# Dense features by DMA into the z buffer, paired row transposes, gathered operand for the self-pair products, and a per-block summation schedule

A Trainium2 kernel in raw Bass, reviewed for correctness before it was run.

## The reference

~~~python
import numpy as np
import jax
import jax.numpy as jnp
def _softmax(x, axis=-1):
    return jax.nn.softmax(x, axis=axis)
def _gelu(x):
    return jax.nn.gelu(x, approximate=True)
def _silu(x):
    return jax.nn.silu(x)
def _sigmoid(x):
    return jax.nn.sigmoid(x)
def _layernorm(x, axis=-1, eps=1e-05):
    m = jnp.mean(x, axis=axis, keepdims=True)
    v = jnp.var(x, axis=axis, keepdims=True)
    return (x - m) / jnp.sqrt(v + eps)
def _scatter_add(tgt, idx, src, axis=0):
    return tgt.at[idx].add(src)
def _segment_sum(src, seg, n):
    return jax.ops.segment_sum(src, seg, n)
kernel_name = 'mk_dlrm_tower_d1_rec_r8_90793b'
def setup_inputs(seed: int=0):
    np.random.seed(seed)
    _w = jnp.asarray
    def _rec_inputs():
        import jax
        import jax.numpy as jnp
        _tk = jax.random.key(seed)
        dense_ctx = jax.random.normal(jax.random.fold_in(_tk, 190), (1024, 16), jnp.float32)
        ids = jnp.stack([jax.random.randint(jax.random.fold_in(_tk, 200 + f), (1024,), 0, v, jnp.int32) for f, v in enumerate([1250, 12500, 12500, 1250, 125000, 1250, 1000, 12500, 12500, 1250, 12500, 1250, 125000, 125000, 1000, 1000, 12500, 1000, 12500, 1000, 12500, 1000, 1250, 1000, 1250, 1250, 1000, 1000, 1250, 1000, 1000, 1000])], axis=1)
        tbl_0 = 0.05 * jax.random.normal(jax.random.fold_in(_tk, 500 + 0), (1250, 64), jnp.float32)
        tbl_1 = 0.05 * jax.random.normal(jax.random.fold_in(_tk, 500 + 1), (12500, 64), jnp.float32)
        tbl_2 = 0.05 * jax.random.normal(jax.random.fold_in(_tk, 500 + 2), (12500, 64), jnp.float32)
        tbl_3 = 0.05 * jax.random.normal(jax.random.fold_in(_tk, 500 + 3), (1250, 64), jnp.float32)
        tbl_4 = 0.05 * jax.random.normal(jax.random.fold_in(_tk, 500 + 4), (125000, 64), jnp.float32)
        tbl_5 = 0.05 * jax.random.normal(jax.random.fold_in(_tk, 500 + 5), (1250, 64), jnp.float32)
        tbl_6 = 0.05 * jax.random.normal(jax.random.fold_in(_tk, 500 + 6), (1000, 64), jnp.float32)
        tbl_7 = 0.05 * jax.random.normal(jax.random.fold_in(_tk, 500 + 7), (12500, 64), jnp.float32)
        tbl_8 = 0.05 * jax.random.normal(jax.random.fold_in(_tk, 500 + 8), (12500, 64), jnp.float32)
        tbl_9 = 0.05 * jax.random.normal(jax.random.fold_in(_tk, 500 + 9), (1250, 64), jnp.float32)
        tbl_10 = 0.05 * jax.random.normal(jax.random.fold_in(_tk, 500 + 10), (12500, 64), jnp.float32)
        tbl_11 = 0.05 * jax.random.normal(jax.random.fold_in(_tk, 500 + 11), (1250, 64), jnp.float32)
        tbl_12 = 0.05 * jax.random.normal(jax.random.fold_in(_tk, 500 + 12), (125000, 64), jnp.float32)
        tbl_13 = 0.05 * jax.random.normal(jax.random.fold_in(_tk, 500 + 13), (125000, 64), jnp.float32)
        tbl_14 = 0.05 * jax.random.normal(jax.random.fold_in(_tk, 500 + 14), (1000, 64), jnp.float32)
        tbl_15 = 0.05 * jax.random.normal(jax.random.fold_in(_tk, 500 + 15), (1000, 64), jnp.float32)
        tbl_16 = 0.05 * jax.random.normal(jax.random.fold_in(_tk, 500 + 16), (12500, 64), jnp.float32)
        tbl_17 = 0.05 * jax.random.normal(jax.random.fold_in(_tk, 500 + 17), (1000, 64), jnp.float32)
        tbl_18 = 0.05 * jax.random.normal(jax.random.fold_in(_tk, 500 + 18), (12500, 64), jnp.float32)
        tbl_19 = 0.05 * jax.random.normal(jax.random.fold_in(_tk, 500 + 19), (1000, 64), jnp.float32)
        tbl_20 = 0.05 * jax.random.normal(jax.random.fold_in(_tk, 500 + 20), (12500, 64), jnp.float32)
        tbl_21 = 0.05 * jax.random.normal(jax.random.fold_in(_tk, 500 + 21), (1000, 64), jnp.float32)
        tbl_22 = 0.05 * jax.random.normal(jax.random.fold_in(_tk, 500 + 22), (1250, 64), jnp.float32)
        tbl_23 = 0.05 * jax.random.normal(jax.random.fold_in(_tk, 500 + 23), (1000, 64), jnp.float32)
        tbl_24 = 0.05 * jax.random.normal(jax.random.fold_in(_tk, 500 + 24), (1250, 64), jnp.float32)
        tbl_25 = 0.05 * jax.random.normal(jax.random.fold_in(_tk, 500 + 25), (1250, 64), jnp.float32)
        tbl_26 = 0.05 * jax.random.normal(jax.random.fold_in(_tk, 500 + 26), (1000, 64), jnp.float32)
        tbl_27 = 0.05 * jax.random.normal(jax.random.fold_in(_tk, 500 + 27), (1000, 64), jnp.float32)
        tbl_28 = 0.05 * jax.random.normal(jax.random.fold_in(_tk, 500 + 28), (1250, 64), jnp.float32)
        tbl_29 = 0.05 * jax.random.normal(jax.random.fold_in(_tk, 500 + 29), (1000, 64), jnp.float32)
        tbl_30 = 0.05 * jax.random.normal(jax.random.fold_in(_tk, 500 + 30), (1000, 64), jnp.float32)
        tbl_31 = 0.05 * jax.random.normal(jax.random.fold_in(_tk, 500 + 31), (1000, 64), jnp.float32)
        _rk = jax.random.fold_in(_tk, 7)
        W_top1 = 0.0441942 * jax.random.normal(jax.random.fold_in(_tk, 801), (512, 512), jnp.float32)
        W_top2 = 0.0441942 * jax.random.normal(jax.random.fold_in(_tk, 802), (512, 256), jnp.float32)
        W_top3 = 0.0625 * jax.random.normal(jax.random.fold_in(_tk, 803), (256, 1), jnp.float32)
        b_top1 = jnp.zeros((512,), jnp.float32)
        b_top2 = jnp.zeros((256,), jnp.float32)
        return (dense_ctx, ids, tbl_0, tbl_1, tbl_2, tbl_3, tbl_4, tbl_5, tbl_6, tbl_7, tbl_8, tbl_9, tbl_10, tbl_11, tbl_12, tbl_13, tbl_14, tbl_15, tbl_16, tbl_17, tbl_18, tbl_19, tbl_20, tbl_21, tbl_22, tbl_23, tbl_24, tbl_25, tbl_26, tbl_27, tbl_28, tbl_29, tbl_30, tbl_31, W_top1, b_top1, W_top2, b_top2, W_top3)
    dense_ctx, ids, tbl_0, tbl_1, tbl_2, tbl_3, tbl_4, tbl_5, tbl_6, tbl_7, tbl_8, tbl_9, tbl_10, tbl_11, tbl_12, tbl_13, tbl_14, tbl_15, tbl_16, tbl_17, tbl_18, tbl_19, tbl_20, tbl_21, tbl_22, tbl_23, tbl_24, tbl_25, tbl_26, tbl_27, tbl_28, tbl_29, tbl_30, tbl_31, W_top1, b_top1, W_top2, b_top2, W_top3 = _rec_inputs()
    def _L0_rec_setup():
        import jax, jax.numpy as jnp
        import numpy as np
        BATCH = 256
        NUM_FIELDS = 32
        EMBED = 64
        NPAIRS = NUM_FIELDS * (NUM_FIELDS - 1) // 2
        ROW, COL = np.triu_indices(NUM_FIELDS, k=1)
        ROW = jnp.asarray(ROW)
        COL = jnp.asarray(COL)
        key = jax.random.key(seed)
        k1, k2 = jax.random.split(key)
        emb_inputs = jax.random.normal(k1, (BATCH, NUM_FIELDS, EMBED), dtype=jnp.float32)
        fan_in = NPAIRS * EMBED
        fan_out = EMBED * EMBED
        std = float(np.sqrt(2.0 / (fan_in + fan_out)))
        kernel = jax.random.normal(k2, (EMBED, NPAIRS, EMBED), dtype=jnp.float32) * std
        return {'emb_inputs': emb_inputs, 'kernel': kernel}
    _L0_rec_all = _L0_rec_setup()
    _L0_rec_in = {k: v for k, v in _L0_rec_all.items() if k in ('kernel',)}
    del _L0_rec_all
    return {'dense_ctx': dense_ctx, 'ids': ids, 'tbl_0': tbl_0, 'tbl_1': tbl_1, 'tbl_2': tbl_2, 'tbl_3': tbl_3, 'tbl_4': tbl_4, 'tbl_5': tbl_5, 'tbl_6': tbl_6, 'tbl_7': tbl_7, 'tbl_8': tbl_8, 'tbl_9': tbl_9, 'tbl_10': tbl_10, 'tbl_11': tbl_11, 'tbl_12': tbl_12, 'tbl_13': tbl_13, 'tbl_14': tbl_14, 'tbl_15': tbl_15, 'tbl_16': tbl_16, 'tbl_17': tbl_17, 'tbl_18': tbl_18, 'tbl_19': tbl_19, 'tbl_20': tbl_20, 'tbl_21': tbl_21, 'tbl_22': tbl_22, 'tbl_23': tbl_23, 'tbl_24': tbl_24, 'tbl_25': tbl_25, 'tbl_26': tbl_26, 'tbl_27': tbl_27, 'tbl_28': tbl_28, 'tbl_29': tbl_29, 'tbl_30': tbl_30, 'tbl_31': tbl_31, 'W_top1': W_top1, 'b_top1': b_top1, 'W_top2': W_top2, 'b_top2': b_top2, 'W_top3': W_top3, 'L0_rec_kernel': _L0_rec_in['kernel']}
def reference(dense_ctx, ids, tbl_0, tbl_1, tbl_2, tbl_3, tbl_4, tbl_5, tbl_6, tbl_7, tbl_8, tbl_9, tbl_10, tbl_11, tbl_12, tbl_13, tbl_14, tbl_15, tbl_16, tbl_17, tbl_18, tbl_19, tbl_20, tbl_21, tbl_22, tbl_23, tbl_24, tbl_25, tbl_26, tbl_27, tbl_28, tbl_29, tbl_30, tbl_31, W_top1, b_top1, W_top2, b_top2, W_top3, L0_rec_kernel):
    import jax
    import jax.numpy as jnp
    def _L0_rec_ref(emb_inputs, kernel):
        import jax, jax.numpy as jnp
        import numpy as np
        BATCH = 256
        NUM_FIELDS = 32
        EMBED = 64
        NPAIRS = NUM_FIELDS * (NUM_FIELDS - 1) // 2
        ROW, COL = np.triu_indices(NUM_FIELDS, k=1)
        ROW = jnp.asarray(ROW)
        COL = jnp.asarray(COL)
        p = emb_inputs[:, ROW]
        q = emb_inputs[:, COL]
        kp = jnp.einsum('bpj,ipj->bpi', p, kernel)
        outputs = jnp.sum(kp * q, axis=-1)
        return outputs[:, None, :]
    e = jnp.stack([tbl_0[ids[:, 0]], tbl_1[ids[:, 1]], tbl_2[ids[:, 2]], tbl_3[ids[:, 3]], tbl_4[ids[:, 4]], tbl_5[ids[:, 5]], tbl_6[ids[:, 6]], tbl_7[ids[:, 7]], tbl_8[ids[:, 8]], tbl_9[ids[:, 9]], tbl_10[ids[:, 10]], tbl_11[ids[:, 11]], tbl_12[ids[:, 12]], tbl_13[ids[:, 13]], tbl_14[ids[:, 14]], tbl_15[ids[:, 15]], tbl_16[ids[:, 16]], tbl_17[ids[:, 17]], tbl_18[ids[:, 18]], tbl_19[ids[:, 19]], tbl_20[ids[:, 20]], tbl_21[ids[:, 21]], tbl_22[ids[:, 22]], tbl_23[ids[:, 23]], tbl_24[ids[:, 24]], tbl_25[ids[:, 25]], tbl_26[ids[:, 26]], tbl_27[ids[:, 27]], tbl_28[ids[:, 28]], tbl_29[ids[:, 29]], tbl_30[ids[:, 30]], tbl_31[ids[:, 31]]], axis=1)
    z = _L0_rec_ref(e, L0_rec_kernel)
    z = z.reshape(z.shape[0], -1)
    h = jnp.concatenate([z, dense_ctx], axis=1)
    h = jnp.maximum(h @ W_top1 + b_top1, 0.0)
    h = jnp.maximum(h @ W_top2 + b_top2, 0.0)
    y = h @ W_top3
    return y
_drawn_inputs = setup_inputs
def setup_inputs(seed=0):
    import zlib
    import numpy as np
    out = dict(_drawn_inputs(seed))
    spreads = {'b_top1': (0.0, 0.1), 'b_top2': (0.0, 0.1)}
    factors = {'tbl_0': 8.0,
     'tbl_1': 8.0,
     'tbl_2': 8.0,
     'tbl_3': 8.0,
     'tbl_4': 8.0,
     'tbl_5': 8.0,
     'tbl_6': 8.0,
     'tbl_7': 8.0,
     'tbl_8': 8.0,
     'tbl_9': 8.0,
     'tbl_10': 8.0,
     'tbl_11': 8.0,
     'tbl_12': 8.0,
     'tbl_13': 8.0,
     'tbl_14': 8.0,
     'tbl_15': 8.0,
     'tbl_16': 8.0,
     'tbl_17': 8.0,
     'tbl_18': 8.0,
     'tbl_19': 8.0,
     'tbl_20': 8.0,
     'tbl_21': 8.0,
     'tbl_22': 8.0,
     'tbl_23': 8.0,
     'tbl_24': 8.0,
     'tbl_25': 8.0,
     'tbl_26': 8.0,
     'tbl_27': 8.0,
     'tbl_28': 8.0,
     'tbl_29': 8.0,
     'tbl_30': 8.0,
     'tbl_31': 8.0,
     'L0_rec_kernel': 8.0}
    for name, (base, spread) in spreads.items():
        noise = np.random.default_rng([zlib.crc32(name.encode()), seed]).standard_normal(out[name].shape)
        drawn = base * np.exp(spread * noise) if base else spread * noise
        out[name] = jnp.asarray(drawn.astype(out[name].dtype))
    for name, factor in factors.items():
        out[name] = (out[name] * factor).astype(out[name].dtype)
    return out
~~~

## The kernel before

This version passed the check below.

~~~python
import numpy as np
import concourse.bass as bass
from concourse import mybir
from contextlib import ExitStack
BATCH, FIELDS, EMBED, DENSE = 1024, 32, 64, 16
PAIRS = FIELDS * (FIELDS - 1) // 2
HID1, HID2 = 512, 256
P = 128
TILES = FIELDS // 2
SIZE = 256
BLOCKS = BATCH // SIZE
SUBS = SIZE // P
DOUBLES = []
for tile in range(TILES):
    DOUBLES += [((tile, s), (tile, s + 1)) for s in range(0, tile - 1, 2)]
    if tile % 4 == 3:
        DOUBLES.append(((tile - 2, tile - 3), (tile, tile - 1)))
    if tile % 8 == 7:
        DOUBLES.append((tile, None))
ND = len(DOUBLES)
QUADS = ND // 2
SLOTS = 16
ZGROUPS = -(-QUADS // SLOTS)
ZROWS = 2 * ZGROUPS
DENSE_SLOT = QUADS % SLOTS
assert ND == 62 and ZGROUPS == 2 and 2 * 4 * 2 * (SLOTS - DENSE_SLOT) == DENSE
def self_tile(tile, bank, half, side):
    return tile - 7 + 4 * side + 2 * bank + (1 - half)
def z_row(d, bank, half, side):
    q, first = divmod(d, 2)
    return 2 * (q // SLOTS) + side, 32 * (2 * first + bank) + 2 * (q % SLOTS) + half
def dense_of(side, k):
    return 8 * side + 2 * k
def tile_of(d):
    return DOUBLES[d][0] if DOUBLES[d][1] is None else DOUBLES[d][1][0]
URING, PRING, NAT, LANES = 3, 8, 16, 8
BURST = 4
def quads_behind(n):
    return range(max(0, (n + 1) // 2 - BURST), (n + 1) // 2 - BURST // 2) if n % BURST == BURST - 1 else ()
STEPS = BLOCKS * TILES
def lane_count(i):
    return 32 * SUBS * (i // LANES + 1)
assert NAT == SUBS * LANES
K_FIRST = [min(d for d in range(ND) if tile_of(d) == tile) for tile in range(2, TILES)] + [ND]
K_AFTER_STEP = [max(0, tile - 3) for tile in range(2, TILES)]
LOOK_UP, LANDING = 1.25, 5.0
DOUBLE, TURN, TRANSPOSE, FILL = 1.3, 0.17, 0.13, 0.23
def plan():
    there = [LANDING + LOOK_UP * 2 * SUBS * (i + 1) for i in range(STEPS)]
    now, step, before, fill = 2.5, 0, [], [0] * STEPS
    for b in range(BLOCKS):
        for d in range(ND):
            here, needed = [], b * TILES + tile_of(d)
            while step < STEPS and (step <= needed or not here and (b * ND + d) % BURST == 0 and there[step] + 2 <= now):
                if there[step] > now:
                    fill[step] = int(0.8 * (there[step] - now) / FILL)
                    now = there[step]
                now += TURN + TRANSPOSE * SUBS + (0.8 if step == needed else 0)
                here.append(step)
                step += 1
            before.append(here)
            now += DOUBLE + 2 * TURN / BURST
    return before, fill
STEPS_BEFORE, FILL_BEFORE = plan()
def tower(nc, ids, tables, kern, dense, w1, b1, w2, b2, w3, out):
    f32, u32 = mybir.dt.float32, mybir.dt.uint32
    ALU, ACT = mybir.AluOpType, mybir.ActivationFunctionType
    with ExitStack() as ctx:
        def sb(name, shape, dt=f32):
            return ctx.enter_context(nc.sbuf_tensor(name, shape, dt))
        def pb(name, shape):
            return ctx.enter_context(nc.psum_tensor(name, shape, f32))
        def sem(name):
            return ctx.enter_context(nc.semaphore(name))
        k_sb = sb("k_sb", [P, ND, 2, P])
        rows = sb("rows", [P, TILES, BATCH])
        nat = sb("nat", [P, NAT, P])
        prod = sb("prod", [P, PRING, 2, 2, SIZE])
        zT = sb("zT", [P, ZROWS, BATCH])
        dense_sb = sb("dense_sb", [P, BATCH])
        w1_sb = sb("w1_sb", [P, ZROWS, HID1])
        w2_sb = sb("w2_sb", [P, HID1 // P, HID2])
        w3_sb = sb("w3_sb", [P, HID2 // P])
        b1_sb = sb("b1_sb", [P, HID1 // P])
        b2_sb = sb("b2_sb", [P, HID2 // P])
        y_sb = sb("y_sb", [P, BATCH // 4])
        ids_sb = sb("ids_sb", [P, BATCH // P * FIELDS], u32)
        ident = sb("ident", [P, P])
        sel = sb("sel", [P, 62])
        sel_dense = sb("sel_dense", [P, 2, 4, 32])
        k_flat = k_sb.rearrange("p d s n -> p (d s n)")
        def h1T(g, cols):
            return k_flat[:, g * BATCH + cols.start:g * BATCH + cols.stop]
        def h2T(g, cols):
            return k_flat[:, (4 + g) * BATCH + cols.start:(4 + g) * BATCH + cols.stop]
        u_ps = pb("u_ps", [P, URING, 2, 2, SIZE])
        t_ps = pb("t_ps", [P, SIZE])
        z_ps = pb("z_ps", [P, 2, SIZE])
        u_flat = u_ps.rearrange("p r h s n -> p (r h) (s n)")
        def h_ps(n):
            return u_flat[:, n % 6, :]
        ids_in, ident_zero, ident_ready = sem("ids_in"), sem("ident_zero"), sem("ident_ready")
        sel_zero, sel_ready = sem("sel_zero"), sem("sel_ready")
        gathered = [sem(f"gathered{s}") for s in range(LANES)]
        transposed, rows_ready = sem("transposed"), sem("rows_ready")
        k_in = [sem(f"k_in{n}") for n in range(TILES)]
        u_ready, prod_ready, summed, z_out = sem("u_ready"), sem("prod_ready"), sem("summed"), sem("z_out")
        dense_zero, dense_in, w1_in, w2_in, small_in = sem("dense_zero"), sem("dense_in"), sem("w1_in"), sem("w2_in"), sem("small_in")
        h1_ps_ready, h1_ready, h2_ps_ready, h2_ready = sem("h1_ps_ready"), sem("h1_ready"), sem("h2_ps_ready"), sem("h2_ready")
        y_ps_ready, y_ready, stored = sem("y_ps_ready"), sem("y_ready"), sem("stored")
        block = ctx.enter_context(nc.Block())
        @block.gpsimd
        def _(pool):
            nc.gpsimd.memset(ident[:], 0.0).then_inc(ident_zero, 1)
            pool.wait_ge(ident_zero, 1)
            nc.gpsimd.affine_select(out=ident[:], in_=ident[:], compare_op=ALU.not_equal, fill=1.0, base=0,
                                    pattern=[[-1, P]], channel_multiplier=1).then_inc(ident_ready, 1)
            pool.wait_ge(ids_in, 16)
            for i in range(STEPS):
                b, tile = divmod(i, TILES)
                if i >= LANES:
                    pool.wait_ge(transposed, i - LANES + 1)
                for n in range(SUBS):
                    for f in (2 * tile, 2 * tile + 1):
                        col = (b * SUBS + n) * FIELDS + f
                        pool.indirect_dma_start(
                            nat[:, i % LANES * SUBS + n, (f % 2) * EMBED:(f % 2 + 1) * EMBED], None, tables[f],
                            bass.IndirectOffsetOnAxis(ids_sb[:, col:col + 1], 0)).then_inc(gathered[i % LANES], 16)
            for n in range(STEPS - LANES, STEPS):
                pool.wait_ge(gathered[n % LANES], lane_count(n))
        @block.sync
        def _(sp):
            sp.dma_start(ids_sb[:], ids).then_inc(ids_in, 16)
            for n, (a, z) in enumerate(zip(K_FIRST, K_FIRST[1:])):
                if K_AFTER_STEP[n]:
                    sp.wait_ge(transposed, K_AFTER_STEP[n])
                sp.dma_start(k_sb[:, a:z], kern[:, a:z]).then_inc(k_in[n + 2], 16)
            sp.wait_ge(dense_zero, 1)
            sp.dma_start(dense_sb[0:DENSE, :], dense).then_inc(dense_in, 16)
            sp.dma_start(w1_sb[:], w1).then_inc(w1_in, 16)
            sp.dma_start(w2_sb[:], w2).then_inc(w2_in, 16)
            sp.dma_start(w3_sb[:], w3).then_inc(small_in, 16)
            sp.dma_start(b1_sb[:], b1).then_inc(small_in, 16)
            sp.dma_start(b2_sb[:], b2).then_inc(small_in, 16)
            sp.wait_ge(y_ready, 4)
            sp.dma_start(out.rearrange("o (k n) -> (o k) n", k=4), y_sb[0:P:32, :]).then_inc(stored, 16)
            sp.wait_ge(stored, 16)
        @block.scalar
        def _(act):
            def rows_out(i):
                b, tile = divmod(i, TILES)
                act.wait_ge(transposed, i + 1)
                nc.scalar.activation(rows[:, tile, b * SIZE:(b + 1) * SIZE], t_ps[:], ACT.Copy).then_inc(rows_ready, 1)
            def z_evacuate(b, g):
                act.wait_ge(summed, b * QUADS + min(QUADS, (g + 1) * SLOTS))
                nc.scalar.activation(zT[:, 2 * g:2 * g + 2, b * SIZE:(b + 1) * SIZE], z_ps[:], ACT.Copy).then_inc(z_out, 1)
            for n in range(BLOCKS * ND):
                for i in STEPS_BEFORE[n]:
                    rows_out(i)
                for q in quads_behind(n):
                    if q % QUADS in (SLOTS - 1, QUADS - 1):
                        z_evacuate(q // QUADS, q % QUADS // SLOTS)
            act.wait_ge(small_in, 48)
            def h1_out(n):
                m, cols = n % 4, slice(n // 4 * 512, (n // 4 + 1) * 512)
                act.wait_ge(h1_ps_ready, n + 1)
                nc.scalar.activation(h1T(m, cols), h_ps(n), ACT.Relu, bias=b1_sb[:, m:m + 1]).then_inc(h1_ready, 1)
            for n in range(3):
                h1_out(n)
            z_evacuate(BLOCKS - 1, ZGROUPS - 1)
            for n in range(3, 8):
                h1_out(n)
            for n in range(4):
                m, cols = n % 2, slice(n // 2 * 512, (n // 2 + 1) * 512)
                act.wait_ge(h2_ps_ready, n + 1)
                nc.scalar.activation(h2T(m, cols), h_ps(8 + n), ACT.Relu, bias=b2_sb[:, m:m + 1]).then_inc(h2_ready, 1)
            act.wait_ge(y_ps_ready, 1)
            for k in (0, 2):
                nc.scalar.activation(y_sb[32 * k:32 * k + 1, :], h_ps(12)[32 * k:32 * k + 1, 0:(BATCH // 4)], ACT.Copy).then_inc(y_ready, 1)
        @block.vector
        def _(dve):
            nc.vector.memset(sel[:], 0.0).then_inc(sel_zero, 1)
            nc.vector.memset(sel_dense[:], 0.0).then_inc(sel_zero, 1)
            nc.vector.memset(dense_sb[:], 0.0).then_inc(dense_zero, 1)
            dve.wait_ge(sel_zero, 2)
            nc.vector.memset(sel[0:EMBED, 30:31], 1.0).then_inc(sel_ready, 1)
            nc.vector.memset(sel[EMBED:P, 31:32], 1.0).then_inc(sel_ready, 1)
            dve.wait_ge(ident_ready, 1)
            for side in range(2):
                for k in range(4):
                    n = dense_of(side, k)
                    nc.vector.tensor_copy(sel_dense[:, side, k, 30:32], ident[:, n:n + 2]).then_inc(sel_ready, 1)
            for n in range(BLOCKS * ND):
                b, d = divmod(n, ND)
                cols = slice(b * SIZE, (b + 1) * SIZE)
                u, to = u_ps[:, n % URING], prod[:, n % PRING]
                dve.wait_ge(u_ready, n + 1)
                if n >= PRING:
                    dve.wait_ge(summed, (n - PRING) // 2 + 1)
                one, two = DOUBLES[d]
                if two is not None:
                    by = rows[:, one[1]:two[1] + 1:two[1] - one[1], cols]
                    op = nc.vector.tensor_tensor(to, u, by.unsqueeze(1).to_broadcast([P, 2, 2, SIZE]), ALU.mult)
                else:
                    for bank in range(2):
                        for half in range(2):
                            part = slice(EMBED * half, EMBED * (half + 1))
                            t = self_tile(one, bank, half, 0)
                            op = nc.vector.tensor_tensor(to[part, bank], u[part, bank], rows[part, t:t + 5:4, cols], ALU.mult)
                op.then_inc(prod_ready, 1)
            dve.wait_ge(y_ps_ready, 1)
            for k in (1, 3):
                nc.vector.tensor_copy(y_sb[32 * k:32 * k + 1, :], h_ps(12)[32 * k:32 * k + 1, 0:(BATCH // 4)]).then_inc(y_ready, 1)
        @block.tensor
        def _(pe):
            def fill(n, count):
                if count and n >= URING:
                    pe.wait_ge(prod_ready, n - URING + 1)
                for _ in range(count):
                    nc.tensor.matmul(u_ps[:, n % URING, 0, 0, 0:P], ident[:], ident[:], start=True, stop=True)
            def transpose(i):
                pe.wait_ge(gathered[i % LANES], lane_count(i))
                if i > 0:
                    pe.wait_ge(rows_ready, i)
                for s in range(SUBS):
                    op = nc.tensor.transpose(t_ps[:, s * P:(s + 1) * P], nat[:, i % LANES * SUBS + s, :], ident[:])
                op.then_inc(transposed, 1)
            def interact(n):
                b, d = divmod(n, ND)
                cols = slice(b * SIZE, (b + 1) * SIZE)
                if n >= URING:
                    pe.wait_ge(prod_ready, n - URING + 1)
                pe.wait_ge(rows_ready, b * TILES + tile_of(d) + 1)
                if b == 0 and d in K_FIRST:
                    pe.wait_ge(k_in[tile_of(d)], 16)
                for side in range(2):
                    u = u_ps[:, n % URING, :, side, :]
                    if DOUBLES[d][1] is not None:
                        tile = DOUBLES[d][side][0]
                        for h in range(2):
                            part = slice(EMBED * h, EMBED * (h + 1))
                            op = nc.tensor.matmul(u[:, h, :], k_sb[part, d, side, :], rows[part, tile, cols], start=True, stop=True)
                    else:
                        for turn in range(2):
                            for h in range(2):
                                bank, half = turn ^ h, 1 - h
                                tile = self_tile(DOUBLES[d][0], bank, half, side)
                                part, into = slice(EMBED * h, EMBED * (h + 1)), slice(EMBED * half, EMBED * (half + 1))
                                op = nc.tensor.matmul(u[into, bank, :], k_sb[part, d, side, EMBED * turn:EMBED * (turn + 1)],
                                                      rows[part, tile, cols], start=True, stop=True)
                op.then_inc(u_ready, 1)
            def add_up(quad):
                b, q = divmod(quad, QUADS)
                g, slot = divmod(q, SLOTS)
                if slot == 0 and (b, g) != (0, 0):
                    pe.wait_ge(z_out, b * ZGROUPS + g)
                if q == SLOTS:
                    if b == 0:
                        pe.wait_ge(dense_in, 16)
                    for side in range(2):
                        for k in range(4):
                            nc.tensor.matmul(z_ps[32 * k:32 * k + 32, side, :], sel_dense[:, side, k, :],
                                             dense_sb[:, b * SIZE:(b + 1) * SIZE], start=side == 0, stop=False)
                n = 2 * quad
                pe.wait_ge(prod_ready, n + 2)
                for k in range(4):
                    op = nc.tensor.matmul(z_ps[32 * k:32 * k + 32, :, :], sel[:, 30 - 2 * slot:62 - 2 * slot],
                                          prod[:, (n + k // 2) % PRING, k % 2], start=q == 0, stop=slot == SLOTS - 1 or q == QUADS - 1)
                op.then_inc(summed, 1)
            pe.wait_ge(ident_ready, 1)
            pe.wait_ge(sel_ready, 10)
            for n in range(BLOCKS * ND):
                for i in STEPS_BEFORE[n]:
                    fill(n, FILL_BEFORE[i])
                    transpose(i)
                interact(n)
                for quad in quads_behind(n):
                    add_up(quad)
            def h1_product(n):
                m, cols = n % 4, slice(n // 4 * 512, (n // 4 + 1) * 512)
                for r in range(ZROWS):
                    op = nc.tensor.matmul(h_ps(n), w1_sb[:, r, m * P:(m + 1) * P], zT[:, r, cols], start=r == 0, stop=r == ZROWS - 1)
                op.then_inc(h1_ps_ready, 1)
            pe.wait_ge(w1_in, 16)
            pe.wait_ge(z_out, (BLOCKS - 1) * ZGROUPS)
            pe.wait_ge(prod_ready, BLOCKS * ND)
            for n in range(3):
                h1_product(n)
            for quad in range(BLOCKS * QUADS - BURST // 2, BLOCKS * QUADS):
                add_up(quad)
            h1_product(3)
            pe.wait_ge(z_out, BLOCKS * ZGROUPS)
            for n in range(4, 8):
                if n >= 6:
                    pe.wait_ge(h1_ready, n - 5)
                h1_product(n)
            pe.wait_ge(w2_in, 16)
            for n in range(4):
                m, cols = n % 2, slice(n // 2 * 512, (n // 2 + 1) * 512)
                pe.wait_ge(h1_ready, max(4 * (n // 2 + 1), n + 3))
                for g in range(HID1 // P):
                    op = nc.tensor.matmul(h_ps(8 + n), w2_sb[:, g, m * P:(m + 1) * P], h1T(g, cols), start=g == 0, stop=g == HID1 // P - 1)
                op.then_inc(h2_ps_ready, 1)
            pe.wait_ge(small_in, 48)
            pe.wait_ge(h2_ready, 4)
            for g in range(HID2 // P):
                for k in range(4):
                    op = nc.tensor.matmul(h_ps(12)[32 * k:32 * k + 1, 0:(BATCH // 4)], w3_sb[:, g:g + 1], h2T(g, slice(k * (BATCH // 4), (k + 1) * (BATCH // 4))),
                                          start=g == 0, stop=g == HID2 // P - 1)
            op.then_inc(y_ps_ready, 1)
def kernel(**inputs):
    import concourse.bacc as bacc
    from concourse.bass_utils import run_bass_kernel_spmd
    nc = bacc.Bacc("TRN2", target_bir_lowering=False, num_devices=1)
    arrays = {}
    def dram(name, a):
        a = np.ascontiguousarray(a)
        arrays[name] = a
        return nc.dram_tensor(name, a.shape, mybir.dt.from_np(a.dtype), kind="ExternalInput").ap()
    k_in = np.asarray(inputs["L0_rec_kernel"])
    w1_in = np.asarray(inputs["W_top1"])
    first = [r * (2 * FIELDS - r - 1) // 2 - r - 1 for r in range(FIELDS)]
    k_rows = np.zeros((2, EMBED, ND, 2, 2, EMBED), k_in.dtype)
    w1_rows = np.zeros((ZROWS, P, HID1), w1_in.dtype)
    for d, double in enumerate(DOUBLES):
        for side in range(2):
            for bank in range(2):
                for half in range(2):
                    if double[1] is not None:
                        tile, s = double[side]
                        pair = first[2 * s + half] + 2 * tile + bank
                        k_rows[bank, :, d, side, half] = k_in[:, pair]
                    else:
                        t = self_tile(double[0], bank, half, side)
                        pair = first[2 * t] + 2 * t + 1
                        k_rows[1 - half, :, d, side, bank ^ 1 - half] = k_in[:, pair].T if half else k_in[:, pair]
                    w1_rows[z_row(d, bank, half, side)] = w1_in[pair]
    for side in range(2):
        for k in range(4):
            for j in range(2):
                w1_rows[2 * (ZGROUPS - 1) + side, 32 * k + 30 + j] = w1_in[PAIRS + dense_of(side, k) + j]
    ids = np.asarray(inputs["ids"]).reshape(BATCH // P, P, FIELDS).transpose(1, 0, 2).reshape(P, -1).view(np.uint32)
    args = [dram("ids", ids), [dram(f"tbl_{f}", np.asarray(inputs[f"tbl_{f}"])) for f in range(FIELDS)],
            dram("kern", k_rows.reshape(P, ND, 2, P)), dram("dense", np.asarray(inputs["dense_ctx"]).T),
            dram("w1", w1_rows.transpose(1, 0, 2)), dram("b1", np.asarray(inputs["b_top1"]).reshape(-1, P).T),
            dram("w2", np.asarray(inputs["W_top2"]).reshape(-1, P, HID2).transpose(1, 0, 2)),
            dram("b2", np.asarray(inputs["b_top2"]).reshape(-1, P).T),
            dram("w3", np.asarray(inputs["W_top3"]).reshape(-1, P).T)]
    out = nc.dram_tensor("out", (1, BATCH), mybir.dt.float32, kind="ExternalOutput").ap()
    tower(nc, *args, out)
    r = run_bass_kernel_spmd(nc, [arrays], core_ids=[0])
    return r.results[0]["out"].reshape(BATCH, 1)
~~~

## The change

The change removes work from the tensor and vector engines. Dense features no longer pass through selection matmuls; small DMAs write them into the two spare rows of each z quadrant after each block is evacuated. From block 1 on, tiles are transposed and evacuated two at a time through a full PSUM bank, and the four vector multiplies of a self-pair double become one multiply against a buffer that the scalar engine gathers. The summation schedule now runs per block, so the last block finishes inside the main loop and the first layer can start at once on blocks 0 and 1.

~~~diff
--- before.py
+++ after.py
@@ -32,37 +32,54 @@
 def dense_of(side, k):
     return 8 * side + 2 * k
 def tile_of(d):
     return DOUBLES[d][0] if DOUBLES[d][1] is None else DOUBLES[d][1][0]
-URING, PRING, NAT, LANES = 3, 8, 16, 8
+URING, PRING, RING = 3, 8, 8
 BURST = 4
 def quads_behind(n):
-    return range(max(0, (n + 1) // 2 - BURST), (n + 1) // 2 - BURST // 2) if n % BURST == BURST - 1 else ()
-STEPS = BLOCKS * TILES
-def lane_count(i):
-    return 32 * SUBS * (i // LANES + 1)
-assert NAT == SUBS * LANES
+    b, d = divmod(n, ND)
+    first = b * QUADS
+    if d == ND - 1:
+        return range(first + QUADS - 3, first + QUADS - (b < BLOCKS - 1))
+    if d == BURST - 1:
+        return range(max(0, first - 1), first)
+    return range(first + d // 2 - 3, first + d // 2 - 1) if d % BURST == BURST - 1 else ()
+LOOKED_UP = BLOCKS * TILES
+def lane_count(m):
+    return 32 * SUBS * (m // RING + 1)
 K_FIRST = [min(d for d in range(ND) if tile_of(d) == tile) for tile in range(2, TILES)] + [ND]
-K_AFTER_STEP = [max(0, tile - 3) for tile in range(2, TILES)]
-LOOK_UP, LANDING = 1.25, 5.0
+K_AFTER_TILE = [max(0, tile - 3) for tile in range(2, TILES)]
+START, TILE_TIME, LANDING = 3.0, 5.0, 2.4
 DOUBLE, TURN, TRANSPOSE, FILL = 1.3, 0.17, 0.13, 0.23
 def plan():
-    there = [LANDING + LOOK_UP * 2 * SUBS * (i + 1) for i in range(STEPS)]
-    now, step, before, fill = 2.5, 0, [], [0] * STEPS
+    issued, there, done = START, [], []
+    now, before, fill = 2.5, [], [0] * LOOKED_UP
+    def landed(m):
+        nonlocal issued
+        while len(there) <= m:
+            n = len(there)
+            issued = max(issued, done[n - RING] if n >= RING else 0) + TILE_TIME
+            there.append(issued + LANDING)
+        return there[m]
     for b in range(BLOCKS):
         for d in range(ND):
             here, needed = [], b * TILES + tile_of(d)
-            while step < STEPS and (step <= needed or not here and (b * ND + d) % BURST == 0 and there[step] + 2 <= now):
-                if there[step] > now:
-                    fill[step] = int(0.8 * (there[step] - now) / FILL)
-                    now = there[step]
-                now += TURN + TRANSPOSE * SUBS + (0.8 if step == needed else 0)
-                here.append(step)
-                step += 1
+            while len(done) < LOOKED_UP:
+                m = len(done)
+                count = 2 if m >= TILES and m % 2 == 0 else 1
+                if m > needed and (here or d % BURST or landed(m + count - 1) + 1 > now):
+                    break
+                last = landed(m + count - 1)
+                if last > now:
+                    fill[m] = int(0.8 * (last - now) / FILL)
+                    now = last
+                now += TURN + TRANSPOSE * SUBS * count + (0.8 if m + count > needed else 0)
+                here.append((m, count))
+                done.extend([now] * count)
             before.append(here)
             now += DOUBLE + 2 * TURN / BURST
     return before, fill
-STEPS_BEFORE, FILL_BEFORE = plan()
+TILES_BEFORE, FILL_BEFORE = plan()
 def tower(nc, ids, tables, kern, dense, w1, b1, w2, b2, w3, out):
     f32, u32 = mybir.dt.float32, mybir.dt.uint32
     ALU, ACT = mybir.AluOpType, mybir.ActivationFunctionType
     with ExitStack() as ctx:
@@ -73,12 +90,12 @@
         def sem(name):
             return ctx.enter_context(nc.semaphore(name))
         k_sb = sb("k_sb", [P, ND, 2, P])
         rows = sb("rows", [P, TILES, BATCH])
-        nat = sb("nat", [P, NAT, P])
+        nat = sb("nat", [P, RING, SUBS, P])
         prod = sb("prod", [P, PRING, 2, 2, SIZE])
         zT = sb("zT", [P, ZROWS, BATCH])
-        dense_sb = sb("dense_sb", [P, BATCH])
+        by_self = sb("by_self", [P, 2, 2, SIZE])
         w1_sb = sb("w1_sb", [P, ZROWS, HID1])
         w2_sb = sb("w2_sb", [P, HID1 // P, HID2])
         w3_sb = sb("w3_sb", [P, HID2 // P])
         b1_sb = sb("b1_sb", [P, HID1 // P])
@@ -86,27 +103,26 @@
         y_sb = sb("y_sb", [P, BATCH // 4])
         ids_sb = sb("ids_sb", [P, BATCH // P * FIELDS], u32)
         ident = sb("ident", [P, P])
         sel = sb("sel", [P, 62])
-        sel_dense = sb("sel_dense", [P, 2, 4, 32])
         k_flat = k_sb.rearrange("p d s n -> p (d s n)")
         def h1T(g, cols):
             return k_flat[:, g * BATCH + cols.start:g * BATCH + cols.stop]
         def h2T(g, cols):
             return k_flat[:, (4 + g) * BATCH + cols.start:(4 + g) * BATCH + cols.stop]
         u_ps = pb("u_ps", [P, URING, 2, 2, SIZE])
-        t_ps = pb("t_ps", [P, SIZE])
+        t_ps = pb("t_ps", [P, 2, SUBS, P])
         z_ps = pb("z_ps", [P, 2, SIZE])
         u_flat = u_ps.rearrange("p r h s n -> p (r h) (s n)")
         def h_ps(n):
             return u_flat[:, n % 6, :]
         ids_in, ident_zero, ident_ready = sem("ids_in"), sem("ident_zero"), sem("ident_ready")
         sel_zero, sel_ready = sem("sel_zero"), sem("sel_ready")
-        gathered = [sem(f"gathered{s}") for s in range(LANES)]
-        transposed, rows_ready = sem("transposed"), sem("rows_ready")
+        gathered = [sem(f"gathered{s}") for s in range(RING)]
+        transposed, rows_ready, by_self_ready = sem("transposed"), sem("rows_ready"), sem("by_self_ready")
         k_in = [sem(f"k_in{n}") for n in range(TILES)]
         u_ready, prod_ready, summed, z_out = sem("u_ready"), sem("prod_ready"), sem("summed"), sem("z_out")
-        dense_zero, dense_in, w1_in, w2_in, small_in = sem("dense_zero"), sem("dense_in"), sem("w1_in"), sem("w2_in"), sem("small_in")
+        dense_in, w1_in, w2_in, small_in = sem("dense_in"), sem("w1_in"), sem("w2_in"), sem("small_in")
         h1_ps_ready, h1_ready, h2_ps_ready, h2_ready = sem("h1_ps_ready"), sem("h1_ready"), sem("h2_ps_ready"), sem("h2_ready")
         y_ps_ready, y_ready, stored = sem("y_ps_ready"), sem("y_ready"), sem("stored")
         block = ctx.enter_context(nc.Block())
         @block.gpsimd
@@ -115,61 +131,76 @@
             pool.wait_ge(ident_zero, 1)
             nc.gpsimd.affine_select(out=ident[:], in_=ident[:], compare_op=ALU.not_equal, fill=1.0, base=0,
                                     pattern=[[-1, P]], channel_multiplier=1).then_inc(ident_ready, 1)
             pool.wait_ge(ids_in, 16)
-            for i in range(STEPS):
-                b, tile = divmod(i, TILES)
-                if i >= LANES:
-                    pool.wait_ge(transposed, i - LANES + 1)
+            for m in range(LOOKED_UP):
+                b, tile = divmod(m, TILES)
+                if m >= RING:
+                    pool.wait_ge(transposed, m - RING + 1)
                 for n in range(SUBS):
-                    for f in (2 * tile, 2 * tile + 1):
+                    for h in range(2):
+                        f = 2 * tile + h
                         col = (b * SUBS + n) * FIELDS + f
                         pool.indirect_dma_start(
-                            nat[:, i % LANES * SUBS + n, (f % 2) * EMBED:(f % 2 + 1) * EMBED], None, tables[f],
-                            bass.IndirectOffsetOnAxis(ids_sb[:, col:col + 1], 0)).then_inc(gathered[i % LANES], 16)
-            for n in range(STEPS - LANES, STEPS):
-                pool.wait_ge(gathered[n % LANES], lane_count(n))
+                            nat[:, m % RING, n, h * EMBED:(h + 1) * EMBED], None, tables[f],
+                            bass.IndirectOffsetOnAxis(ids_sb[:, col:col + 1], 0)).then_inc(gathered[m % RING], 16)
+            for m in range(LOOKED_UP - RING, LOOKED_UP):
+                pool.wait_ge(gathered[m % RING], lane_count(m))
         @block.sync
         def _(sp):
             sp.dma_start(ids_sb[:], ids).then_inc(ids_in, 16)
             for n, (a, z) in enumerate(zip(K_FIRST, K_FIRST[1:])):
-                if K_AFTER_STEP[n]:
-                    sp.wait_ge(transposed, K_AFTER_STEP[n])
+                if K_AFTER_TILE[n]:
+                    sp.wait_ge(transposed, K_AFTER_TILE[n])
                 sp.dma_start(k_sb[:, a:z], kern[:, a:z]).then_inc(k_in[n + 2], 16)
-            sp.wait_ge(dense_zero, 1)
-            sp.dma_start(dense_sb[0:DENSE, :], dense).then_inc(dense_in, 16)
             sp.dma_start(w1_sb[:], w1).then_inc(w1_in, 16)
             sp.dma_start(w2_sb[:], w2).then_inc(w2_in, 16)
             sp.dma_start(w3_sb[:], w3).then_inc(small_in, 16)
             sp.dma_start(b1_sb[:], b1).then_inc(small_in, 16)
             sp.dma_start(b2_sb[:], b2).then_inc(small_in, 16)
+            for b in range(BLOCKS):
+                sp.wait_ge(z_out, (b + 1) * ZGROUPS)
+                cols = slice(b * SIZE, (b + 1) * SIZE)
+                for k in range(4):
+                    row = 32 * k + 2 * DENSE_SLOT
+                    sp.dma_start(zT[row:row + 2, ZROWS - 2:ZROWS, cols], dense[k, :, :, cols]).then_inc(dense_in, 16)
             sp.wait_ge(y_ready, 4)
             sp.dma_start(out.rearrange("o (k n) -> (o k) n", k=4), y_sb[0:P:32, :]).then_inc(stored, 16)
             sp.wait_ge(stored, 16)
         @block.scalar
         def _(act):
-            def rows_out(i):
-                b, tile = divmod(i, TILES)
-                act.wait_ge(transposed, i + 1)
-                nc.scalar.activation(rows[:, tile, b * SIZE:(b + 1) * SIZE], t_ps[:], ACT.Copy).then_inc(rows_ready, 1)
+            def rows_out(m, count):
+                b, tile = divmod(m, TILES)
+                act.wait_ge(transposed, m + count)
+                nc.scalar.activation(rows[:, tile:tile + count, b * SIZE:(b + 1) * SIZE],
+                                     t_ps[:, 0:count].rearrange("p t n c -> p t (n c)"), ACT.Copy).then_inc(rows_ready, count)
+            def gather_by_self(b, tile):
+                n = b * ND + DOUBLES.index((tile, None))
+                act.wait_ge(rows_ready, b * TILES + tile + 1)
+                if n > DOUBLES.index((TILES // 2 - 1, None)):
+                    act.wait_ge(prod_ready, max(m for m in range(n) if DOUBLES[m % ND][1] is None) + 1)
+                flat = by_self.rearrange("p s b n -> p (s b) n")
+                for half in range(2):
+                    part, t = slice(EMBED * half, EMBED * (half + 1)), self_tile(tile, 0, half, 0)
+                    nc.scalar.activation(flat[part], rows[part, t:t + 7:2, b * SIZE:(b + 1) * SIZE], ACT.Copy).then_inc(by_self_ready, 1)
             def z_evacuate(b, g):
                 act.wait_ge(summed, b * QUADS + min(QUADS, (g + 1) * SLOTS))
                 nc.scalar.activation(zT[:, 2 * g:2 * g + 2, b * SIZE:(b + 1) * SIZE], z_ps[:], ACT.Copy).then_inc(z_out, 1)
             for n in range(BLOCKS * ND):
-                for i in STEPS_BEFORE[n]:
-                    rows_out(i)
+                for m, count in TILES_BEFORE[n]:
+                    rows_out(m, count)
+                b, d = divmod(n + 3, ND)
+                if b < BLOCKS and DOUBLES[d][1] is None:
+                    gather_by_self(b, DOUBLES[d][0])
                 for q in quads_behind(n):
                     if q % QUADS in (SLOTS - 1, QUADS - 1):
                         z_evacuate(q // QUADS, q % QUADS // SLOTS)
             act.wait_ge(small_in, 48)
             def h1_out(n):
                 m, cols = n % 4, slice(n // 4 * 512, (n // 4 + 1) * 512)
                 act.wait_ge(h1_ps_ready, n + 1)
                 nc.scalar.activation(h1T(m, cols), h_ps(n), ACT.Relu, bias=b1_sb[:, m:m + 1]).then_inc(h1_ready, 1)
-            for n in range(3):
-                h1_out(n)
-            z_evacuate(BLOCKS - 1, ZGROUPS - 1)
-            for n in range(3, 8):
+            for n in range(8):
                 h1_out(n)
             for n in range(4):
                 m, cols = n % 2, slice(n // 2 * 512, (n // 2 + 1) * 512)
                 act.wait_ge(h2_ps_ready, n + 1)
@@ -179,18 +210,11 @@
                 nc.scalar.activation(y_sb[32 * k:32 * k + 1, :], h_ps(12)[32 * k:32 * k + 1, 0:(BATCH // 4)], ACT.Copy).then_inc(y_ready, 1)
         @block.vector
         def _(dve):
             nc.vector.memset(sel[:], 0.0).then_inc(sel_zero, 1)
-            nc.vector.memset(sel_dense[:], 0.0).then_inc(sel_zero, 1)
-            nc.vector.memset(dense_sb[:], 0.0).then_inc(dense_zero, 1)
-            dve.wait_ge(sel_zero, 2)
+            dve.wait_ge(sel_zero, 1)
             nc.vector.memset(sel[0:EMBED, 30:31], 1.0).then_inc(sel_ready, 1)
             nc.vector.memset(sel[EMBED:P, 31:32], 1.0).then_inc(sel_ready, 1)
-            dve.wait_ge(ident_ready, 1)
-            for side in range(2):
-                for k in range(4):
-                    n = dense_of(side, k)
-                    nc.vector.tensor_copy(sel_dense[:, side, k, 30:32], ident[:, n:n + 2]).then_inc(sel_ready, 1)
             for n in range(BLOCKS * ND):
                 b, d = divmod(n, ND)
                 cols = slice(b * SIZE, (b + 1) * SIZE)
                 u, to = u_ps[:, n % URING], prod[:, n % PRING]
@@ -201,13 +225,10 @@
                 if two is not None:
                     by = rows[:, one[1]:two[1] + 1:two[1] - one[1], cols]
                     op = nc.vector.tensor_tensor(to, u, by.unsqueeze(1).to_broadcast([P, 2, 2, SIZE]), ALU.mult)
                 else:
-                    for bank in range(2):
-                        for half in range(2):
-                            part = slice(EMBED * half, EMBED * (half + 1))
-                            t = self_tile(one, bank, half, 0)
-                            op = nc.vector.tensor_tensor(to[part, bank], u[part, bank], rows[part, t:t + 5:4, cols], ALU.mult)
+                    dve.wait_ge(by_self_ready, 2 * sum(DOUBLES[m % ND][1] is None for m in range(n + 1)))
+                    op = nc.vector.tensor_tensor(to, u, by_self.rearrange("p s b n -> p b s n"), ALU.mult)
                 op.then_inc(prod_ready, 1)
             dve.wait_ge(y_ps_ready, 1)
             for k in (1, 3):
                 nc.vector.tensor_copy(y_sb[32 * k:32 * k + 1, :], h_ps(12)[32 * k:32 * k + 1, 0:(BATCH // 4)]).then_inc(y_ready, 1)
@@ -217,15 +238,17 @@
                 if count and n >= URING:
                     pe.wait_ge(prod_ready, n - URING + 1)
                 for _ in range(count):
                     nc.tensor.matmul(u_ps[:, n % URING, 0, 0, 0:P], ident[:], ident[:], start=True, stop=True)
-            def transpose(i):
-                pe.wait_ge(gathered[i % LANES], lane_count(i))
-                if i > 0:
-                    pe.wait_ge(rows_ready, i)
-                for s in range(SUBS):
-                    op = nc.tensor.transpose(t_ps[:, s * P:(s + 1) * P], nat[:, i % LANES * SUBS + s, :], ident[:])
-                op.then_inc(transposed, 1)
+            def transpose(m, count):
+                for t in range(m, m + count):
+                    pe.wait_ge(gathered[t % RING], lane_count(t))
+                if m > 0:
+                    pe.wait_ge(rows_ready, m)
+                for t in range(count):
+                    for s in range(SUBS):
+                        op = nc.tensor.transpose(t_ps[:, t, s, :], nat[:, (m + t) % RING, s, :], ident[:])
+                op.then_inc(transposed, count)
             def interact(n):
                 b, d = divmod(n, ND)
                 cols = slice(b * SIZE, (b + 1) * SIZE)
                 if n >= URING:
@@ -253,27 +276,20 @@
                 b, q = divmod(quad, QUADS)
                 g, slot = divmod(q, SLOTS)
                 if slot == 0 and (b, g) != (0, 0):
                     pe.wait_ge(z_out, b * ZGROUPS + g)
-                if q == SLOTS:
-                    if b == 0:
-                        pe.wait_ge(dense_in, 16)
-                    for side in range(2):
-                        for k in range(4):
-                            nc.tensor.matmul(z_ps[32 * k:32 * k + 32, side, :], sel_dense[:, side, k, :],
-                                             dense_sb[:, b * SIZE:(b + 1) * SIZE], start=side == 0, stop=False)
                 n = 2 * quad
                 pe.wait_ge(prod_ready, n + 2)
                 for k in range(4):
                     op = nc.tensor.matmul(z_ps[32 * k:32 * k + 32, :, :], sel[:, 30 - 2 * slot:62 - 2 * slot],
-                                          prod[:, (n + k // 2) % PRING, k % 2], start=q == 0, stop=slot == SLOTS - 1 or q == QUADS - 1)
+                                          prod[:, (n + k // 2) % PRING, k % 2], start=slot == 0, stop=slot == SLOTS - 1 or q == QUADS - 1)
                 op.then_inc(summed, 1)
             pe.wait_ge(ident_ready, 1)
-            pe.wait_ge(sel_ready, 10)
+            pe.wait_ge(sel_ready, 2)
             for n in range(BLOCKS * ND):
-                for i in STEPS_BEFORE[n]:
-                    fill(n, FILL_BEFORE[i])
-                    transpose(i)
+                for m, count in TILES_BEFORE[n]:
+                    fill(n, FILL_BEFORE[m])
+                    transpose(m, count)
                 interact(n)
                 for quad in quads_behind(n):
                     add_up(quad)
             def h1_product(n):
@@ -281,16 +297,15 @@
                 for r in range(ZROWS):
                     op = nc.tensor.matmul(h_ps(n), w1_sb[:, r, m * P:(m + 1) * P], zT[:, r, cols], start=r == 0, stop=r == ZROWS - 1)
                 op.then_inc(h1_ps_ready, 1)
             pe.wait_ge(w1_in, 16)
-            pe.wait_ge(z_out, (BLOCKS - 1) * ZGROUPS)
+            pe.wait_ge(z_out, (BLOCKS - 2) * ZGROUPS)
+            pe.wait_ge(dense_in, (BLOCKS - 2) * 64)
             pe.wait_ge(prod_ready, BLOCKS * ND)
-            for n in range(3):
+            for n in range(4):
                 h1_product(n)
-            for quad in range(BLOCKS * QUADS - BURST // 2, BLOCKS * QUADS):
-                add_up(quad)
-            h1_product(3)
             pe.wait_ge(z_out, BLOCKS * ZGROUPS)
+            pe.wait_ge(dense_in, BLOCKS * 64)
             for n in range(4, 8):
                 if n >= 6:
                     pe.wait_ge(h1_ready, n - 5)
                 h1_product(n)
@@ -340,9 +355,9 @@
             for j in range(2):
                 w1_rows[2 * (ZGROUPS - 1) + side, 32 * k + 30 + j] = w1_in[PAIRS + dense_of(side, k) + j]
     ids = np.asarray(inputs["ids"]).reshape(BATCH // P, P, FIELDS).transpose(1, 0, 2).reshape(P, -1).view(np.uint32)
     args = [dram("ids", ids), [dram(f"tbl_{f}", np.asarray(inputs[f"tbl_{f}"])) for f in range(FIELDS)],
-            dram("kern", k_rows.reshape(P, ND, 2, P)), dram("dense", np.asarray(inputs["dense_ctx"]).T),
+            dram("kern", k_rows.reshape(P, ND, 2, P)), dram("dense", np.asarray(inputs["dense_ctx"]).T.reshape(2, 4, 2, BATCH).transpose(1, 2, 0, 3)),
             dram("w1", w1_rows.transpose(1, 0, 2)), dram("b1", np.asarray(inputs["b_top1"]).reshape(-1, P).T),
             dram("w2", np.asarray(inputs["W_top2"]).reshape(-1, P, HID2).transpose(1, 0, 2)),
             dram("b2", np.asarray(inputs["b_top2"]).reshape(-1, P).T),
             dram("w3", np.asarray(inputs["W_top3"]).reshape(-1, P).T)]
~~~

## The check

The check is the build for the chip, then a run in the instruction-level simulator with its race detector on. The run must end, and the outputs must be finite and agree with the reference within bounds. The ways it can end:

A. it passes
B. a data race: two accesses to the same memory (SBUF, PSUM or DRAM) that nothing orders, a PSUM bank conflict among them
C. a semaphore race: a wait that different increments can meet, or an increment or clear that is not ordered with a wait and can change what the wait sees
D. deadlock or hang: instructions wait on each other for ever, whether the build finds the cycle, the simulator stops, or the run times out
E. NaN or inf turns up in an output or on the way
F. wrong values: finite, but they differ from the reference by more than the check allows
G. a read of memory that was never written or still holds another tile's data, or an access out of bounds
H. the build refuses the kernel: no space, an operand or instruction that the hardware rules do not allow, or a check of the builder such as low-precision accumulation
I. the chip stops the program with an error

## The review, before the run

**Dense rows and `dense_in` (least trust).** SP issues four DMAs per block after `sp.wait_ge(z_out, (b + 1) * ZGROUPS)`, each adding 16 to the one semaphore `dense_in`. That is 64 per block and 256 in all.

PE waits twice: `pe.wait_ge(dense_in, (BLOCKS - 2) * 64)`, which is 128, and later 256. The second wait needs every increment and is sound.

The first is meant to say that the eight DMAs of blocks 0 and 1 have landed. SP never waits on `dense_in`. It issues block 2 at `z_out >= 6`, which ACT reaches near d = 3 of block 3, long before PE arrives at the 128 wait. Block 3's DMAs need only `z_out >= 8` and may also be out.

So 192 to 256 counts can compete for a threshold of 128. Block 2's 64 could stand in for a late DMA of block 0 or 1. The Trainium skill, "DMA: Bandwidth & Descriptors", says completion is not FIFO per issuing engine and that such a shared count can pass early.

In simulated time the early DMAs land a whole block sooner, so values should be right. The order is still not proven. Every other DMA semaphore here either waits for its full total (`small_in` 48) or orders its next increment behind the wait (`gathered`). `k_in` has one semaphore per tile.

**z rows.** ACT writes `zT`, then the DMA overwrites partitions 32k+30 and 32k+31; `z_out` orders them. The host layout [k, j, side, batch] matches `dense_of` and `w1_rows`. The summing matmul writes all 32 rows of a quadrant, so the spare rows hold zeros first. `start=slot == 0` opens each group on its own quadrant, which is right now that no dense matmul precedes q = 16.

**Quad schedule.** d = 7, 11, ..., 59 give quads 0–27. d = 61 gives 28 and 29, plus 30 in the last block. Otherwise d = 3 of the next block gives quad 30. Each quad occurs once, in order. Product n needs quad (n-8)//2. Two places to check at the turn from block 0 to block 1 are product 68 (quad 30, summed after n = 65, needed by interact 71) and product 70 (quad 31, summed after n = 69, needed by interact 73). Both hold. `add_up` of quad 31 waits `z_out >= 2`, which ACT supplies at n = 65. No cycle found.

**Transposes.** `t_ps` is now 512 fp32, one bank; `u_ps` takes six and `z_ps` one, so all eight are used exactly. From m = 16, m stays even, so a pair never crosses a block. `transposed` and `rows_ready` rise by `count`, and the waits `m + count` and `m` match. Slot reuse waits `transposed >= m - 7`; gathering tile m+1 needs m-6, already reached. Each lane receives 64 per use, matching `lane_count`. The increments of 2 on compute instructions are new here, a small build risk.

**`by_self`.** Tiles t, t+2, t+4, t+6 fall at index 2*side+bank, as `self_tile` requires. The largest slice is 9:16:2, in bounds. The permuted operand has three free dimensions, like the existing broadcast operand. DVE waits for two increments per self double. ACT waits for the previous self product before overwriting. The gather runs three doubles early, at d = 11 and 58; tiles 7 and 15 are out by d = 10 and 53, so ACT does not wait on its own later work.

**Tail.** z evacuation (3,1) falls at n = 247 and `z_out` totals 8. Banks 0–3 are written after `prod_ready >= 248`; products 6 and 7 reuse banks behind `h1_ready`. `sel_ready` totals 2 and `sel_zero` 1, as waited. SBUF use does not grow: `by_self` replaces `dense_sb` byte for byte and `sel_dense` is gone. fp32 throughout, with the same sums.

Everything else closes; the 128 threshold does not.

A 25%, B 9%, C 54%, D 2%, E 1%, F 2%, G 1%, H 5%, I 1%.

Forecast: C.

## The result

The version failed with a semaphore race.

~~~text
SemaphoreRace: PE (I-4330) waits for semaphore $136 dense_in >= 128, which can be met by SP (I-925) (incremented it to 16), SP (I-926) (incremented it to 32), SP (I-927) (incremented it to 48), SP (I-928) (incremented it to 64), SP (I-930) (incremented it to 80), SP (I-931) (incremented it to 96), SP (I-932) (incremented it to 112), SP (I-933) (incremented it to 128) and also by SP (I-930) (incremented it to 80), SP (I-931) (incremented it to 96), SP (I-932) (incremented it to 112), SP (I-933) (incremented it to 128), SP (I-935) (incremented it to 144), SP (I-936) (incremented it to 160), SP (I-937) (incremented it to 176), SP (I-938) (incremented it to 192): on hardware the wait may pass after either.
~~~

## The repair

A later version passed the same check. Against the failing version:

~~~diff
--- before.py
+++ after.py
@@ -121,7 +121,8 @@
         transposed, rows_ready, by_self_ready = sem("transposed"), sem("rows_ready"), sem("by_self_ready")
         k_in = [sem(f"k_in{n}") for n in range(TILES)]
         u_ready, prod_ready, summed, z_out = sem("u_ready"), sem("prod_ready"), sem("summed"), sem("z_out")
-        dense_in, w1_in, w2_in, small_in = sem("dense_in"), sem("w1_in"), sem("w2_in"), sem("small_in")
+        dense_in = [sem(f"dense_in{b}") for b in range(BLOCKS)]
+        w1_in, w2_in, small_in = sem("w1_in"), sem("w2_in"), sem("small_in")
         h1_ps_ready, h1_ready, h2_ps_ready, h2_ready = sem("h1_ps_ready"), sem("h1_ready"), sem("h2_ps_ready"), sem("h2_ready")
         y_ps_ready, y_ready, stored = sem("y_ps_ready"), sem("y_ready"), sem("stored")
         block = ctx.enter_context(nc.Block())
@@ -162,7 +163,7 @@
                 cols = slice(b * SIZE, (b + 1) * SIZE)
                 for k in range(4):
                     row = 32 * k + 2 * DENSE_SLOT
-                    sp.dma_start(zT[row:row + 2, ZROWS - 2:ZROWS, cols], dense[k, :, :, cols]).then_inc(dense_in, 16)
+                    sp.dma_start(zT[row:row + 2, ZROWS - 2:ZROWS, cols], dense[k, :, :, cols]).then_inc(dense_in[b], 16)
             sp.wait_ge(y_ready, 4)
             sp.dma_start(out.rearrange("o (k n) -> (o k) n", k=4), y_sb[0:P:32, :]).then_inc(stored, 16)
             sp.wait_ge(stored, 16)
@@ -299,12 +300,14 @@
                 op.then_inc(h1_ps_ready, 1)
             pe.wait_ge(w1_in, 16)
             pe.wait_ge(z_out, (BLOCKS - 2) * ZGROUPS)
-            pe.wait_ge(dense_in, (BLOCKS - 2) * 64)
+            for b in range(BLOCKS - 2):
+                pe.wait_ge(dense_in[b], 64)
             pe.wait_ge(prod_ready, BLOCKS * ND)
             for n in range(4):
                 h1_product(n)
             pe.wait_ge(z_out, BLOCKS * ZGROUPS)
-            pe.wait_ge(dense_in, BLOCKS * 64)
+            for b in range(BLOCKS - 2, BLOCKS):
+                pe.wait_ge(dense_in[b], 64)
             for n in range(4, 8):
                 if n >= 6:
                     pe.wait_ge(h1_ready, n - 5)
~~~

## Why

**The fault.** In the block loop on SP, each block `b` waits for `sp.wait_ge(z_out, (b + 1) * ZGROUPS)` and then starts four DMAs. Every one of them ends in `.then_inc(dense_in, 16)`. That is 64 counts per block on one semaphore, 256 over four blocks.

PE waits on this semaphore twice. The second wait, `pe.wait_ge(dense_in, BLOCKS * 64)`, asks for 256, so it needs every increment. The first, `pe.wait_ge(dense_in, (BLOCKS - 2) * 64)`, asks for 128, a partial sum. It is meant to say that the eight DMAs of blocks 0 and 1 have landed, but any eight completions satisfy it.

**Why other completions are possible.** SP has no wait on `dense_in`, so nothing makes block 0's DMAs finish before block 2's begin. Block 2's DMAs are held only by `z_out >= 6`. The sixth increment is the evacuation of block 2's last group, which follows quad 92, summed at n = 189 (block 3, d = 3).

PE executes that sum inside its main loop, and the 128 wait stands after the loop. PE also passes `pe.wait_ge(z_out, b * ZGROUPS + g)` with value 7 for the second group of block 3. Block 2's DMAs may therefore already be issued when PE arrives at 128.

**The message.** Its first list is I-925 to I-928 and I-930 to I-933. Taken in program order, these are blocks 0 and 1, with the count going from 16 to 128. Its second list is I-930 to I-933 and I-935 to I-938, blocks 1 and 2, labelled 80 to 192. Those are again eight increments of 16, so 128, with none from block 0. Both sets meet the wait, and only the first is the intended one.

**What an early pass would expose.** After the wait, `h1_product(0)` to `h1_product(3)` read `zT` columns 0 to 511, which are blocks 0 and 1. Before the DMA, rows 32k+30 and 32k+31 of the last two `zT` rows hold zeros. They come from the evacuation, because no slot above 14 is used in the second group. A missing DMA would drop those dense features from the first layer without an error.

**The repair.** `dense_in` becomes a list with one semaphore per block, SP increments `dense_in[b]`, and each PE wait is for 64 on one block's semaphore. Exactly four DMAs increment each one, so 64 is its full total and no other block can stand in. This cures the ordering and does not merely quiet the checker: the wait now proves that block's data has landed.

The new declaration, the new increment and the first pair of waits remove the fault. The second wait had to be rewritten because the name is now a list; its old total of 256 was sound. Splitting off `w1_in, w2_in, small_in` only makes room for the list. Nothing else in the kernel changes, and the later version passed.

**Not settled.** The message does not name block 3's DMAs. They wait for `z_out >= 8`. The last sum behind that count stands before the 128 wait in PE's code order, and nothing holds the eighth evacuation back until that wait has passed, so they look like further candidates. No run shows whether two semaphores, one for blocks 0–1 and one for 2–3, would also pass (not run).

## On a chip

Harm is possible but needs a DMA of block 0 or 1 that is still unfinished when PE, past its main loop, starts the first layer; the result would be silently wrong first-layer values (not run). The skill page "DMA: Bandwidth & Descriptors" reports stale reads when DMAs in flight share one semaphore. By its rule a copy with two partitions outermost on both sides uses at most two engines, so at least 14 of each 16 counts are posted at issue, and the tenth DMA (block 2) would bring the count to at least 140 whether or not any data had landed.

## The review in hindsight

The forecast was right, and the cause named was the one the tool reported. The deciding step was to ask which increments can reach 128, not whether the totals agree: "SP never waits on `dense_in`", then "Block 2's 64 could stand in for a late DMA of block 0 or 1." The second list in the message is that substitution. The contrast with the 256 wait, which "needs every increment and is sound", separated the bad threshold from the good one on the same semaphore.

One gap remains. The review argued from completions arriving late or out of order, and did not count what is posted at issue. The two-partition shape of the copies, and the counts a hardware-issued DMA posts at once, would have shown that a partial total says even less than that about landed data.

## What to carry to other kernels

When one DMA becomes several on a shared semaphore, list every increment that can be issued before each wait passes, not only those meant for it. A threshold below that total can be met by the wrong increments unless something makes the intended DMAs land before the later ones are issued; issuing the intended DMAs much earlier does not settle it. Repairs to consider are waiting for the full total, ordering the later increments behind the wait, or giving each group of DMAs its own semaphore and waiting for that group's whole total; after any of them, check again which increments can meet each wait. Pay particular attention when a consumer is split into an early wait for part of the data and a later wait for the rest.
